# A change to a kernel

A Trainium2 kernel in Tile. Each change is traced through the code before it is run; then its result is given, and at the end why.

## The inputs

From the reference program:

~~~python
kernel_name = 'mk_conv_seq_d2_conv_nchw256_7e3a4a'
~~~

The reference program's inputs, by name, type and shape:

~~~text
x: float32 [2, 256, 64, 64]
L0_conv_mask: float32 [2, 1, 32, 32]
L0_conv_Wq: float32 [256, 256]
L0_conv_bq: float32 [256]
L0_conv_Wk: float32 [256, 256]
L0_conv_bk: float32 [256]
L0_conv_Wv: float32 [256, 256]
L0_conv_bv: float32 [256]
L0_conv_Wf: float32 [256, 512]
L0_conv_bf: float32 [256]
L1_conv_qkv_w: float32 [256, 768]
L1_conv_qkv_b: float32 [768]
L1_conv_out_w: float32 [256, 256]
L1_conv_out_b: float32 [256]
L1_conv_ca_w1: float32 [256, 64]
L1_conv_ca_b1: float32 [64]
L1_conv_ca_w2: float32 [64, 256]
L1_conv_ca_b2: float32 [256]
L1_conv_sa_w1: float32 [64, 4, 7, 7]
L1_conv_sa_b1: float32 [64]
L1_conv_bn1_g: float32 [64]
L1_conv_bn1_b: float32 [64]
L1_conv_bn1_m: float32 [64]
L1_conv_bn1_v: float32 [64]
L1_conv_sa_w2: float32 [256, 1, 7, 7]
L1_conv_sa_b2: float32 [256]
L1_conv_bn2_g: float32 [256]
L1_conv_bn2_b: float32 [256]
L1_conv_bn2_m: float32 [256]
L1_conv_bn2_v: float32 [256]
~~~

## The kernel

This version passes the check below. Parts that the changes do not touch are left out, as marked.

~~~python
import math
from collections import deque
from contextlib import ExitStack
import concourse.bass as bass
import concourse.tile as tile
from concourse import mybir
from concourse.masks import make_identity
from concourse._compat import with_exitstack
F32 = mybir.dt.float32
I32 = mybir.dt.int32
AF = mybir.ActivationFunctionType
ALU = mybir.AluOpType
AX = mybir.AxisListType
PSUM = bass.MemoryType.PSUM
B, C, H, W = 2, 256, 64, 64
N = H * W
P = 128
KC = C // P
CH = 512
NCHUNK = N // CH
HEADS0, HD0 = 8, 32
NPAIR = HEADS0 // 2
HG = 4
NMB = N // P
PB = 4
NPIECE = NMB // PB
AHEAD = 2
EB = 8
DN = 8
EARLY = 9
HEADS1, HD1 = 4, 64
WS = 8
NW = W // WS
CR = 64
KS, PAD = 7, 3
WP = W + 2 * PAD
RB = 30
BLOCKS = ((0, 0, 24), (17, 24, 40), (34, 40, 64))
HALVES = (slice(0, 64), slice(64, 128))
NG = C // 4
UG = 4
UQ = UG // 4
NU = NG // UG
UW = UG * KS
EPS = 1e-5
ROOM = 4 * len(BLOCKS) * UG * WP
SCALE0 = 1.0 / math.sqrt(HD0)
SAFE = 60.0
@with_exitstack
def conv_seq_kernel(ctx: ExitStack, tc: tile.TileContext, a, out):
    nc = tc.nc
    const = ctx.enter_context(tc.tile_pool(name="const", bufs=1))
    dram = ctx.enter_context(tc.tile_pool(name="dram", bufs=1, space=bass.MemoryType.DRAM))
    psum = ctx.enter_context(ExitStack())
    ps = {}
    def psum_layout(name, pairs, ones):
        psum.close()
        for k, n in (("pair", pairs), ("one", ones)):
            ps[k] = psum.enter_context(
                tc.tile_pool(name=f"ps{name}{k}", bufs=n, space=PSUM)
            )
    def psum2(name):
        return ps["pair"].tile([P, 2, CH], F32, tag="s", name=name)
    def psum1(name):
        return ps["one"].tile([P, CH], F32, tag="h", name=name)
    psum_layout("0", 3, 2)
    ident = const.tile([P, P], F32, name="ident")
    make_identity(nc, ident)
    ones = const.tile([P, P], F32, name="ones")
    nc.gpsimd.memset(ones, 1.0)
    headsum = const.tile([P, 32], F32, name="headsum")
# ... lines 72 to 74 left out
    keysum = const.tile([P, HEADS0, 4, HEADS0], F32, name="keysum")
# ... lines 76 to 78 left out
    foldsum = const.tile([P, 3, 4, HEADS0], F32, name="foldsum")
    nc.gpsimd.memset(foldsum, 0.0)
    for h in range(HEADS0):
        n, rows = (0, 32) if h < HG else (1 + (h - HG) // 2, 64)
        p = rows * (h % HG if h < HG else h % 2)
        nc.gpsimd.memset(foldsum[p : p + rows, n, :, h : h + 1], 1.0)
    foldsum = foldsum.rearrange("p n i h -> p n (i h)")
    xo = const.tile([P, KC, WS, WP], F32, name="xo")
    nc.gpsimd.memset(xo, 0.0)
    cbias1 = const.tile([P, NU], F32, name="cbias1")
    q_s = {
        (b, c): dram.tile([P, KC * CH], F32, name=f"qs_{b}_{c}")
        for b in range(B)
        for c in range(NCHUNK)
    }
    inv_s = {
        (b, c): dram.tile([HG, KC, 4, P], F32, name=f"invs_{b}_{c}")
        for b in range(B)
        for c in range(NCHUNK)
    }
    mask_s = dram.tile([B, NCHUNK, CH], F32, name="masks")
    x_s = dram.tile([B, len(BLOCKS), P, NG, WP], F32, name="xs")
    w_s = dram.tile([NU, P, 2 * 32 * UW], F32, name="ws")
    k_s, v_s = (
        {
            (b, g, p): dram.tile([P, PB * P], F32, name=f"{n}s_{b}_{g}_{p}")
# ... lines 105 to 111 left out
    def weight(name, shape, src):
        t = const.tile(shape, F32, name=name)
        pending.append((t, src))
        return t
    wf = weight("WfT", [P, 2 * KC, C], a["WfT"].rearrange("(k p) o -> p k o", p=P))
# ... lines 117 to 124 left out
    cb1 = const.tile([P, 1], F32, name="ca_b1")
    cw2 = const.tile([P, C], F32, name="ca_w2")
    for h in range(2):
        pending.append((cb1[64 * h : 64 * h + 64], a["ca_b1"]))
        pending.append((cw2[64 * h : 64 * h + 64], a["ca_w2"]))
    zero_s = dram.tile([P, 2 * 32 * UW], F32, name="zeros")
    r1_s = dram.tile([32 + 4, NU, UW], F32, name="r1s")
    r2_s = dram.tile([32 + 4, NU, 4, UW // 4], F32, name="r2s")
    def prepare(mk, cwp):
        h2 = H // 2
        m3s, mhs = [], []
        for b in range(B):
            m3 = mk.tile([h2, 3, h2 + 2], F32, tag="m3", name=f"m3_{b}")
# ... lines 138 to 144 left out
            nc.gpsimd.dma_start(m3[h2 - 1 : h2, 2, 1 : h2 + 1], a["mask"][b][h2 - 1 : h2, :])
            m3s.append(m3)
        rows = 32 + 4
        bn1 = cwp.tile([rows, NG, 5], F32, name="bn1")
# ... lines 149 to 151 left out
        raw1 = cwp.tile([rows, NG, KS], F32, name="raw1")
# ... lines 153 to 156 left out
        bj = cwp.tile([P, NU, 5], F32, name="bj")
# ... lines 158 to 160 left out
        bn2 = cwp.tile([rows, 2, 16, 10], F32, name="bn2")
# ... lines 162 to 170 left out
        raw2 = cwp.tile([rows, 16, 4, KS], F32, name="raw2")
# ... lines 172 to 177 left out
        m1 = cwp.tile([rows, NG, KS], F32, name="m1")
        nc.gpsimd.memset(m1, 0.0)
        m2 = cwp.tile([rows, NU, 4, UQ, KS], F32, name="m2")
        nc.gpsimd.memset(m2, 0.0)
        zero = cwp.tile([P, 2 * 32 * UW], F32, name="zero")
# ... lines 183 to 191 left out
        for b, m3 in enumerate(m3s):
            nc.vector.tensor_copy(m3[:, :, 0:1], m3[:, :, 1:2])
            nc.vector.tensor_copy(m3[:, :, h2 + 1 : h2 + 2], m3[:, :, h2 : h2 + 1])
            mid = mk.tile([h2, h2 + 2], F32, tag="mid", name=f"mid_{b}")
            nc.vector.tensor_scalar_mul(mid, m3[:, 1], 0.75)
            mv = mk.tile([h2, 2, h2 + 2], F32, tag="mv", name=f"mv_{b}")
            mh = mk.tile([h2, 2, h2, 2], F32, tag="mh", name=f"mh_{b}")
# ... lines 199 to 202 left out
            m75 = mk.tile([h2, 2, h2], F32, tag="m75", name=f"m75_{b}")
            nc.vector.tensor_scalar_mul(m75, mv[:, :, 1 : h2 + 1], 0.75)
            for o in range(2):
                nc.vector.scalar_tensor_tensor(
                    mh[:, :, :, o], mv[:, :, 2 * o : 2 * o + h2], 0.25, m75, ALU.mult, ALU.add
                )
            for c in range(NCHUNK):
                dst = mask_s[b, c].rearrange("(w r o x) -> o r w x", w=NW, r=4, o=2)
                for o in range(2):
# ... lines 212 to 229 left out
        ):
            g, beta, mean, var, cbias = (t[:, :, i] for i in range(5))
            sc, sh = (cwp.tile(list(g.shape), F32, name=name + i) for i in ("_sc", "_sh"))
            nc.vector.tensor_scalar_add(sc, var, EPS)
            norms.append((g, beta, mean, cbias, sc, sh))
        for n in norms:
            nc.scalar.activation(n[4], n[4], AF.Sqrt)
# ... lines 237 to 243 left out
        (sc1, _), (_, shj), (sc2, sh2) = (n[4:] for n in norms)
# ... lines 245 to 278 left out
    def spread(row, n):
        f = row.shape[-1]
        return row.rearrange("p u f -> u p f").to_broadcast([NU, n, f])
# ... lines 282 to 310 left out
    nm = const.tile([P, B * NCHUNK // 4], F32, name="nm")
    flag = const.tile([1, 1], I32, name="flag")
    warm = const.tile([1, 1], F32, name="warm")
    with (
        tc.tile_pool(name="mk", bufs=2) as mk,
        tc.tile_pool(name="w0", bufs=1) as w0,
        tc.tile_pool(name="st0", bufs=2) as st0,
        tc.tile_pool(name="x0", bufs=1) as x0,
        tc.tile_pool(name="cw", bufs=1) as cwp,
        tc.manual_schedule(),
    ):
        wqk = []
        for n in ("WqT", "WkT", "WvT"):
            t = w0.tile([P, KC, C], F32, name=n)
            nc.scalar.dma_start(t, a[n].rearrange("(k p) o -> p k o", p=P))
            wqk.append(t)
        wq, wk, wv = wqk
        bias = {}
        for n in ("bq", "bk"):
            t = w0.tile([P, KC], F32, name=n)
# ... lines 331 to 333 left out
            bias[n] = t
        chunks = [(b, c) for b in range(B) for c in range(NCHUNK)]
        xs0 = []
        def load_chunk():
            if len(xs0) == len(chunks):
                return
            b, c = chunks[len(xs0)]
            x = x0.tile([P, KC, CH], F32, name=f"x0_{b}_{c}")
            src = a["x"][b].rearrange("(k p) h w -> p k (h w)", p=P)
            nc.sync.dma_start(x, src[:, :, c * CH : (c + 1) * CH])
            xs0.append(x)
        def norms(i, tops):
            s = psum1(f"nrm_{i}")
            for n in range(2 * KC):
                s_ = s[32 * n : 32 * n + 32, 0 : CH // 4]
                nc.tensor.matmul(
                    s_, headsum, tops[:, n].rearrange("p c n -> p (c n)"), start=True, stop=True
                )
            nc.vector.tensor_reduce(nm[:, i : i + 1], s[:, 0 : CH // 4], AX.X, ALU.max)
        prepared = prepare(mk, cwp)
        next(prepared)
        for _ in range(3):
            load_chunk()
        last = None
        for i, (b, c) in enumerate(chunks):
            load_chunk()
            x = xs0[i]
            sq = st0.tile([P, 2 * KC, CH], F32, tag="sq", name=f"sq_{b}_{c}")
            if i % 4 == 0:
                tops = st0.tile([P, 2 * KC, 4, CH // 16], F32, tag="top16", name=f"top16_{i}")
            for n, w in (("q", wq), ("k", wk)):
# ... lines 365 to 377 left out
                t = st0.tile([P, KC, CH], F32, tag=n, name=f"{n}st_{b}_{c}")
                bt = bias["b" + n]
                for g in range(KC):
                    nc.scalar.activation(
                        t[:, g, :], s[:, g, :], AF.Identity, bias=bt[:, g : g + 1]
                    )
                nc.scalar.activation(sq[:, 0:KC] if n == "q" else sq[:, KC:], t, AF.Square)
                if n == "q":
                    nc.sync.dma_start(q_s[b, c], t.rearrange("p g n -> p (g n)"))
                else:
                    for g in range(KC):
                        nc.sync.dma_start(k_s[b, g, c], t[:, g, :])
            nc.vector.tensor_reduce(
                tops[:, :, i % 4], sq.rearrange("p g (n f) -> p g n f", f=16), AX.X, ALU.max
            )
            if i and i % 4 == 0:
                norms(i // 4 - 1, last)
            last = tops
# ... lines 396 to 399 left out
        top = w0.tile([P, 1], F32, name="top")
        for i, (b, c) in enumerate(chunks):
# ... lines 402 to 412 left out
            v = st0.tile([P, KC, 4, P], F32, tag="v", name=f"vst_{b}_{c}")
# ... lines 414 to 422 left out
            elif i == 1:
                nc.tensor.matmul(row[0:1, 0:P], top, ident, start=True, stop=True)
                qk2 = w0.tile([1, 2], F32, name="qk2")
                nc.vector.tensor_reduce(
                    qk2, row[0:1, 0:P].rearrange("p (i r) -> p i r", i=2), AX.X, ALU.max
                )
                prod = w0.tile([1, 1], F32, name="prod")
# ... lines 430 to 444 left out
        for _ in prepared:
            pass
    psum.close()
    def by_columns(out, weights, x, start, stop):
        for o in range(0, weights.shape[-1], 32):
            nc.tensor.matmul(
                out[o : o + 32], weights[:, o : o + 32], x, start=start, stop=stop
            )
    def pipeline(arm, shifted, pools):
        fp, xpool, gp, wp, avp, ctx_conv = pools
        cpool = ctx_conv.enter_context(tc.tile_pool(name=f"conv{arm}", bufs=1))
        ep = ctx_conv.enter_context(tc.tile_pool(name=f"e{arm}", bufs=EB))
        att = ExitStack()
        kvp = att.enter_context(tc.tile_pool(name=f"kv{arm}", bufs=AHEAD + 1))
        qp = att.enter_context(tc.tile_pool(name=f"q{arm}", bufs=2))
        psum_layout(f"att{arm}", 2, 3)
        slots = [
            (b, c, g, m)
            for b in range(B)
            for c in range(NCHUNK)
            for g in range(KC)
            for m in range(NMB)
        ]
        kts, vts, qts, xts, fts, mts, folds = {}, {}, {}, {}, {}, {}, {}
        es, acc, first, totals = {}, {}, {}, {}
        now = [0]
        later = deque()
        stages = deque()
        def at(delay, action):
            later.append((now[0] + delay, action))
        def load_piece(n):
            if n * PB >= len(slots):
                return
            b, c, g, m = slots[n * PB]
            p = m // PB
            nm_ = f"{arm}_{b}_{c}_{g}_{p}"
            k = kvp.tile([P, PB * P], F32, tag="k", name=f"k{nm_}")
            nc.sync.dma_start(k, k_s[b, g, p])
            v = kvp.tile([P, PB, P], F32, tag="v", name=f"v{nm_}")
            nc.sync.dma_start(v, v_s[b, g, p].rearrange("p (m d) -> p m d", m=PB))
            kts[b, c, g, p], vts[b, c, g, p] = k, v
        def load_q(b, c):
            q = qp.tile([P, KC, CH], F32, tag="q", name=f"q{arm}_{b}_{c}")
            nc.sync.dma_start(q, q_s[b, c].rearrange("p (g n) -> p g n", g=KC))
            qts[b, c] = q
        def load_x(b, c):
            x = xpool.tile([P, KC, CH], F32, tag="x", name=f"x{arm}_{b}_{c}")
            src = a["x"][b].rearrange("(k p) h w -> p k (h w)", p=P)
            nc.sync.dma_start(x, src[:, :, c * CH : (c + 1) * CH])
            xts[b, c] = x
            mc = gp.tile([P, CH], F32, tag="mc", name=f"mc{arm}_{b}_{c}")
            nc.sync.dma_start(mc, mask_s[b, c].partition_broadcast(P))
            mts[b, c] = mc
        def row_max(b, c, g):
            q = qts[b, c]
            mx = gp.tile([P, 4, HG, NCHUNK], F32, tag="mx", name=f"mx{arm}_{b}_{c}_{g}")
            for p in range(NPIECE):
                k = kvp.tile([P, PB * P], F32, tag="k", name=f"kx{arm}_{b}_{c}_{g}_{p}")
                nc.sync.dma_start(k, k_s[b, g, p])
                for nb in range(4):
                    for hh in range(2):
                        s = psum2(f"s1{arm}_{b}_{c}_{g}_{nb}_{p}_{hh}")
                        for h in range(2):
                            j = 2 * hh + h
                            r = slice(32 * j, 32 * j + 32)
                            nc.tensor.matmul(
                                s[:, h, :],
                                q[r, g, nb * P : (nb + 1) * P],
                                k[r, :],
                                start=True,
                                stop=True,
                            )
                        nc.vector.tensor_reduce(
                            mx[:, nb, 2 * hh : 2 * hh + 2, p], s, AX.X, ALU.max
                        )
            neg = gp.tile([P, 4, HG], F32, tag="neg", name=f"neg{arm}_{b}_{c}_{g}")
            nc.vector.tensor_reduce(neg, mx, AX.X, ALU.max, negate=True)
            rows = gp.tile([P, CH], F32, tag="rows", name=f"rows{arm}_{b}_{c}_{g}")
            for j in range(HG):
                s = psum2(f"sh{arm}_{b}_{c}_{g}_{j}")
                r = slice(32 * j, 32 * j + 1)
                for nb in range(4):
                    nc.tensor.matmul(
                        s[r, 0, nb * P : (nb + 1) * P],
                        neg[:, nb, j : j + 1],
                        ident,
                        start=True,
                        stop=True,
                    )
                nc.vector.tensor_copy(rows[r, :], s[r, 0, :])
            return rows
        shift = [None]
        def scores(i):
            b, c, g, m = slots[i]
            if shifted and m == 0:
                shift[0] = row_max(b, c, g)
            k, q = kts[b, c, g, m // PB], qts[b, c]
# ... lines 542 to 546 left out
            for j in range(HG):
                r = slice(32 * j, 32 * j + 32)
                for o in HALVES:
                    nc.tensor.matmul(
                        heads[j][o], k[r, cols][:, o], q[r, g, :], start=True, stop=not shifted
                    )
            if shifted:
                for j in range(HG):
                    r = slice(32 * j, 32 * j + 1)
                    for o in HALVES:
                        nc.tensor.matmul(
                            heads[j][o], ones[r, o], shift[0][r, :], start=False, stop=True
                        )
            e = es[i] = ep.tile([P, HG, CH], F32, tag="e", name=f"e{arm}_{i}")
            def exp(tile, h):
                nc.scalar.activation(e[:, h, :], tile, AF.Exp, scale=SCALE0)
            for part in parts[:-1]:
                exp(*part)
            return lambda: exp(*parts[-1])
        def fold(total, b, c, g):
            if g == 0:
                t = cpool.tile([P, 2 * 32 * UW], F32, tag="w0", name=f"fold{arm}_{b}_{c}")
                folds[b, c] = [t[:, n * CH : (n + 1) * CH] for n in range(3)]
            rows = 32 * (g + 1)
            for k in range(P // rows):
                for h in range(HG):
                    dst = folds[b, c][0 if g == 0 else 1 + h // 2]
                    p = rows * (h if g == 0 else h % 2)
                    nc.gpsimd.dma_start(
                        dst[p : p + rows],
                        total[rows * k : rows * k + rows, h, :],
                        accum_op=ALU.add if k else ALU.bypass,
                    )
        def products(i):
            b, c, g, m = slots[i]
            chains = 1 if (b, c) == (B - 1, NCHUNK - 1) else 2
            folded = (b, c) < (B - 1, NCHUNK - 2)
            if m == 0:
                acc[0] = avp.tile([P, CH], F32, tag="av", name=f"av{arm}_{i}")
                acc[1] = ep.tile([P, HG, CH], F32, tag="sum", name=f"sum{arm}_{i}", bufs=3)
                totals[b, c, g] = acc[1]
                if chains == 2:
                    room = cpool.tile([P, ROOM], F32, tag="room", name=f"odd{arm}_{i}")
# ... lines 590 to 595 left out
                nc.tensor.matmul(av[r, :], v[:, m % PB, r], e[:, j, :], start=start, stop=stop)
            e = es.pop(i)
            if m < chains:
                first[m] = e
            else:
                total = acc[1 + m % chains]
                nc.vector.tensor_add(total, first.pop(m % chains, total), e)
            if stop and chains == 2:
                nc.vector.tensor_add(acc[1], acc[1], acc[2])
            if stop:
                if g == 0:
                    fts[b, c] = fp.tile([P, KC, CH], F32, tag="f", name=f"f{arm}_{b}_{c}")
                f = fts[b, c]
                nc.scalar.copy(f[:, g, :], av)
                if folded:
                    fold(totals.pop((b, c, g)), b, c, g)
                if g == 0:
                    return
                both = [] if folded else [totals.pop((b, c, gg)) for gg in range(KC)]
                parts = folds.pop((b, c), [])
                inv = fp.tile([P, P], F32, tag="inv", name=f"inv{arm}_{i}")
                rd = fp.tile([P, KC, 4, P], F32, tag="rd", name=f"rd{arm}_{i}")
                def denominators():
                    s = psum2(f"dn{arm}_{i}")
                    terms = [
                        (keysum[:, h].rearrange("p i h -> p (i h)"), both[h // HG][:, h % HG, :])
                        for h in range(HEADS0 if both else 0)
                    ]
                    terms += [(foldsum[:, n], part) for n, part in enumerate(parts)]
                    for n, (weights, x) in enumerate(terms):
                        for q in range(4):
                            r = slice(32 * q, 32 * q + 32)
                            nc.tensor.matmul(
                                s[r, 0, 0:P],
                                weights,
                                x[:, q * P : (q + 1) * P],
                                start=(n == 0),
                                stop=(n == len(terms) - 1),
                            )
                    nc.scalar.copy(inv, s[:, 0, 0:P])
                def store_inv(engines):
                    for q in range(4):
                        engines[q % len(engines)].dma_start(
                            inv_s[b, c][:, :, q].rearrange("h g n -> g h n"),
                            inv[32 * q : 32 * q + HEADS0],
                        )
                def spread(engines):
                    for h in range(HG):
                        engines[h % len(engines)].dma_start(
                            rd[32 * h : 32 * h + 32].rearrange("p g q n -> p (g q n)"),
                            inv_s[b, c][h].rearrange("g q n -> (g q n)").partition_broadcast(32),
                        )
                late = EB + 1 if (b, c) == (0, 0) else 0
                wait = DN + 2 * folded
                at(wait, denominators)
                at(wait + 1, lambda: nc.vector.reciprocal(inv, inv))
                queues = (nc.gpsimd,)
                if (b, c) == (B - 1, NCHUNK - 1):
                    queues = (nc.sync, nc.gpsimd)
                at(wait + 1, lambda: store_inv(queues))
                at(wait + 1, lambda: spread(queues))
                at(wait + 7 + late, lambda: nc.vector.tensor_mul(f, f, rd.rearrange("p g q n -> p g (q n)")))
        def stage(b, c):
            x, f = xts.pop((b, c)), fts.pop((b, c))
            tag = f"{arm}_{b}_{c}"
            mc = mts.pop((b, c))
            s = psum2(f"hy{tag}")
            t = gp.tile([P, KC, CH], F32, tag="t", name=f"t{tag}")
            x1 = gp.tile([P, KC, CH], F32, tag="x1", name=f"x1{tag}")
            xw = [x[:, kc, :].rearrange("p (r w c) -> p w r c", r=WS, w=NW) for kc in range(KC)]
            for half in range(2):
                for oc in range(KC):
                    for kc in range(KC * half, KC * half + KC):
                        by_columns(
                            s[:, oc, :],
                            wf[:, kc, oc * P : (oc + 1) * P],
                            f[:, kc - KC, :] if half else xw[kc],
                            start=(kc == 0),
                            stop=(kc == 2 * KC - 1),
                        )
            for oc in range(KC):
                nc.scalar.activation(
                    t[:, oc, :], s[:, oc, :], AF.Identity, bias=bf[:, oc : oc + 1]
                )
            for oc in range(KC):
                nc.vector.tensor_mul(t[:, oc, :], t[:, oc, :], mc)
                win = "p (w r c) -> p w r c"
                nc.vector.tensor_add(
                    x1[:, oc, :].rearrange(win, w=NW, r=WS),
                    t[:, oc, :].rearrange(win, w=NW, r=WS),
                    xw[oc],
                )
            nxt = (b, c + 1) if c + 1 < NCHUNK else (b + 1, 0)
            if nxt[0] < B:
                load_x(*nxt)
            yield True
            half = CH // 2
            toks = [slice(half * h, half * h + half) for h in range(2)]
            s = psum2(f"ca1{tag}")
            for kc in range(KC):
                for h in range(2):
                    by_columns(
                        s[64 * h : 64 * h + 64, 0, 0:half],
                        cw1[:, kc, :],
                        x1[:, kc, toks[h]],
                        start=(kc == 0),
                        stop=(kc == KC - 1),
                    )
            gt = gp.tile([P, half], F32, tag="g", name=f"g{tag}")
            nc.scalar.activation(gt, s[:, 0, 0:half], AF.Relu, bias=cb1)
            yield
            s = psum2(f"ca2{tag}")
            for oc in range(KC):
                for h in range(2):
                    r = slice(64 * h, 64 * h + 64)
                    nc.tensor.matmul(
                        s[:, h, half * oc : half * oc + half],
                        cw2[r, oc * P : (oc + 1) * P],
                        gt[r, :],
                        start=True,
                        stop=True,
                    )
            t = gp.tile([P, KC, CH], F32, tag="t", name=f"sg{tag}")
            for oc in range(KC):
                nc.scalar.activation(
                    t[:, oc, :].rearrange("p (h n) -> p h n", h=2),
                    s[:, :, half * oc : half * oc + half],
                    AF.Tanh,
                    bias=cb2[:, oc : oc + 1],
                    scale=0.5,
                )
            u = wp.tile([P, KC, CH], F32, tag="u", name=f"u{tag}")
            nc.vector.scalar_tensor_tensor(u, t, 1.0, x1, ALU.add, ALU.mult)
            yield True
            qks, es_, mxs, sums = [], [], [], []
            def project(hc):
                s = psum2(f"qk{tag}_{hc}")
                for j in range(2):
                    o = (KC * j + hc) * P
                    for kc in range(KC):
                        by_columns(
                            s[:, j, :],
                            wqkv[:, kc, o : o + P],
                            u[:, kc, :],
                            start=(kc == 0),
                            stop=(kc == KC - 1),
                        )
                return s
            def project_out(hc, s):
                qk = wp.tile([P, 2, CH], F32, tag=f"qk{hc}", name=f"qk{tag}_{hc}")
                for j in range(2):
                    n = KC * j + hc
                    nc.scalar.activation(
                        qk[:, j, :],
                        s[:, j, :],
                        AF.Identity,
                        bias=bqkv[:, n : n + 1],
                        scale=0.5 * HD1**-0.5 if j == 0 else 0.5,
                    )
                qks.append(qk)
            def window_scores(hc):
                qk = qks[hc]
                s = psum2(f"sc{tag}_{hc}")
                for t in range(4):
                    for w in range(2):
                        for h in range(2):
                            r = slice(64 * h, 64 * h + 64)
                            p = 64 * ((w + t) % 2)
                            tok = slice(t * P + 64 * w, t * P + 64 * w + 64)
                            nc.tensor.matmul(
                                s[p : p + 64, h, 64 * t : 64 * t + 64],
                                qk[r, 0, tok],
                                qk[r, 1, tok],
                                start=True,
                                stop=True,
                            )
                e = wp.tile([P, 8, 64], F32, tag=f"ew{hc}", name=f"ew{tag}_{hc}")
                nc.scalar.copy(
                    e.rearrange("p (h n) k -> p h (n k)", h=2), s[:, :, 0 : 4 * 64]
                )
                mx = gp.tile([P, 8], F32, tag=f"mxw{hc}", name=f"mxw{tag}_{hc}")
                nc.vector.tensor_reduce(mx, e, AX.X, ALU.max, negate=True)
                es_.append(e)
                mxs.append(mx)
            def window_exp(hc):
                e, mx = es_[hc], mxs[hc]
                rs = gp.tile([P, 8], F32, tag=f"rsw{hc}", name=f"rsw{tag}_{hc}")
                for n in range(8):
                    nc.scalar.activation(
                        e[:, n, :],
                        e[:, n, :],
                        AF.Exp,
                        bias=mx[:, n : n + 1],
                        accum_out=rs[:, n : n + 1],
                    )
                sums.append(rs)
            def normalise(hc):
                e, rs = es_[hc], sums[hc]
                nc.vector.reciprocal(rs, rs)
                nc.vector.tensor_mul(e, e, rs.unsqueeze(2).to_broadcast([P, 8, 64]))
            project_out(0, project(0))
            yield True
            window_scores(0)
            yield
            s = project(1)
            window_exp(0)
            project_out(1, s)
            yield True
            window_scores(1)
            normalise(0)
            yield
            v = wp.tile([P, 4, C], F32, tag="vw", name=f"vw{tag}")
            s = psum2(f"vw{tag}")
            sv = s.rearrange("p a (t o) -> p (a t) o", t=2)
            for t in range(4):
                for kc in range(KC):
                    by_columns(
                        sv[:, t, :],
                        u[:, kc, t * P : (t + 1) * P],
                        wqkv[:, kc, 2 * C : 3 * C],
                        start=(kc == 0),
# ... lines 817 to 819 left out
            nc.scalar.copy(v, sv)
            yield True
            normalise(1)
            yield
            s = psum2(f"pt{tag}")
            st = s.rearrange("p a (t c h q) -> p a t c h q", t=2, c=KC, h=2)
            for hc in range(KC):
                for h in range(2):
                    for tt in range(2):
                        for odd in range(2):
                            for w in range(2):
                                r = slice(64 * w, 64 * w + 64)
                                p = 64 * ((w + odd) % 2)
                                nc.tensor.matmul(
                                    st[r, odd, tt, hc, h, :],
                                    es_[hc][p : p + 64, 4 * h + 2 * tt + odd, :],
                                    ident[p : p + 64, p : p + 64],
                                    start=True,
                                    stop=True,
                                )
            pt = wp.tile([P, 2, 2, KC, 2, 64], F32, tag="pt", name=f"pt{tag}")
            nc.scalar.copy(pt, st)
            yield True
            s = psum2(f"o{tag}")
            o = s.rearrange("p w (a t q) -> p w a t q", a=KC, t=4)
            for hc in range(2):
                for t in range(4):
                    for w in range(2):
                        for h in range(2):
                            n = 2 * hc + h
                            r = slice(64 * w, 64 * w + 64)
                            nc.tensor.matmul(
                                o[64 * h : 64 * h + 64, w, hc, t, :],
                                v[r, t, n * HD1 : (n + 1) * HD1],
                                pt[r, t % 2, t // 2, hc, h, :],
                                start=True,
                                stop=True,
                            )
            ots = []
            for kc in range(KC):
                ot = wp.tile([P, CH], F32, tag=f"ew{kc}", name=f"ot{tag}_{kc}")
                ots.append(ot)
                nc.scalar.activation(
                    ot.rearrange("p (t w q) -> p w t q", t=4, w=2),
# ... lines 864 to 866 left out
                )
            yield True
            s = psum2(f"op{tag}")
            y = gp.tile([P, KC, CH], F32, tag="t", name=f"y{tag}")
# ... lines 871 to 882 left out
            for oc in range(KC):
# ... lines 884 to 888 left out
                for n, (x0, _, _) in enumerate(BLOCKS):
# ... lines 890 to 892 left out
                    for h in range(2):
                        q = 2 * oc + h
                        p = 32 * q + 1 - x0
                        eng = nc.sync if h == 1 and (b, c) == (B - 1, NCHUNK - 1) else nc.gpsimd
                        eng.dma_start(
                            x_s[b, n, p + r0 : p + r1].rearrange("r g w -> g r w"),
                            xo[64 * h : 64 * h + 64, oc, r0 - WS * c : r1 - WS * c, :],
                        )
        items = [(u, (0,)) for u in range(EARLY)] + [(u, (1,)) for u in range(2, EARLY)]
        items += [(u, (0, 1)) for u in range(EARLY, NU - 1)]
        items += [(NU - 1, (0,)), (NU - 1, (1,)), (1, (1,)), (0, (1,))]
        staged, held = [], deque()
        def convolve():
            nb = len(BLOCKS)
            early, xcs, ycs = [], [], []
            room = cpool.tile([P, ROOM], F32, tag="room", name=f"xe{arm}")
            room = room.rearrange("p (k n g w) -> p k n g w", k=4, n=nb, g=UG)
            for k in range(4):
                early.append(room[:, k])
            for k in range(2):
                t = cpool.tile([P, B * nb, WP], F32, name=f"yc{arm}{k}")
                nc.gpsimd.memset(t, 0.0)
                ycs.append(t)
            xs, ws, ys = {}, {}, {}
            weights = deque([*range(1, NU), 1])
            dst = out.rearrange("b (g i) r w -> b i r g w", i=4)
            def load_w(u):
                if u >= NU:
                    return
                n = 2 * 32 * UW
                if u == 0:
                    t = cpool.tile([P, n], F32, tag="w0", name=f"w{arm}{u}")
                else:
                    t = ep.tile([P, HG, CH], F32, tag="e", name=f"w{arm}{u}")
                    t = t.rearrange("p h n -> p (h n)")[:, 0:n]
                nc.sync.dma_start(t, w_s[u])
                ws[u] = t
            def load_x(k):
                u, images = items[k]
                x = xs[k] = early[k % 4] if k < EARLY else xcs[(k - EARLY) % len(xcs)]
                for i, b in enumerate(images):
                    nc.sync.dma_start(
                        x[:, nb * i : nb * i + nb].rearrange("p n g w -> p n (g w)"),
                        x_s[b, :, :, UG * u : UG * u + UG, :].rearrange("n p g w -> p n (g w)"),
                    )
            def load_rows(k):
                while len(xs) < min(k + 1, len(items)) and (
                    staged or B - 1 not in items[len(xs)][1]
                ):
                    load_x(len(xs))
# ... lines 943 to 950 left out
                    for j in range(4):
                        nc.tensor.matmul(
                            s[32 * j : 32 * j + 32, 0 : n * W],
                            w[:, j, d, :],
                            xs[k][:, 0:n, j, d : d + W],
                            start=(d == 0),
                            stop=(d == KS - 1),
                        )
                y = ys[k] = ycs[k % 2]
                nc.scalar.activation(
                    y[:, 0:n, PAD : PAD + W],
                    s[:, 0 : n * W].rearrange("p (n x) -> p n x", x=W),
                    AF.Relu,
                    bias=cbias1[:, u : u + 1],
                )
            def conv2(k):
                u, images = items[k]
                n = nb * len(images)
                y = ys.pop(k)
                w = ws[u][:, 32 * UW :].rearrange("p (m d) -> p d m", d=KS)
                tiles = [psum2(f"c2{arm}{k}_{hh}") for hh in range(2)]
                for d in range(KS):
                    for j in range(4):
                        r = slice(32 * j, 32 * j + 32)
                        for o in HALVES:
                            nc.tensor.matmul(
                                tiles[j // 2][o, j % 2, 0 : n * W],
                                w[r, d, o],
                                y[r, 0:n, d : d + W],
                                start=(d == 0),
                                stop=(d == KS - 1),
                            )
                zs = []
                for m in range(len(images)):
                    z = pool.tile([P, 4, nb * W], F32, tag="z", name=f"z{arm}{k}_{m}", bufs=4)
                    for hh in range(2):
                        nc.scalar.activation(
                            z[:, 2 * hh : 2 * hh + 2, :],
                            tiles[hh][:, :, m * nb * W : (m + 1) * nb * W],
                            AF.Tanh,
                            scale=0.5,
                        )
                    nc.scalar.activation(z, z, AF.Copy, bias=0.25, scale=0.25)
                    zs.append(z.rearrange("p j (n x) -> p j n x", x=W))
                while held:
                    held.popleft()()
                return zs
            def gate(k, zs):
                u, images = items[k]
                for m in range(len(images)):
                    x = xs[k][:, nb * m : nb * m + nb, :, PAD : PAD + W]
                    nc.vector.tensor_mul(zs[m], zs[m], x.rearrange("p n g x -> p g n x"))
            def store(k, zs):
                u, images = items[k]
                engines = (nc.gpsimd, nc.gpsimd, nc.sync)
                if k == len(items) - 1:
                    engines = (nc.scalar, nc.sync)
                elif k == len(items) - 2:
                    engines = (nc.scalar, nc.sync, nc.sync)
                elif k == len(items) - 3:
                    engines = (nc.gpsimd, nc.sync, nc.sync)
                elif len(images) == 2:
                    engines = (nc.gpsimd, nc.sync)
                stores = 0
                for m, b in enumerate(images):
                    for n, (x0, r0, r1) in enumerate(BLOCKS):
                        for i in range(4):
                            p = 32 * i + 1 - x0
                            stores += 1
                            args = (
                                dst[b, i, r0:r1, UG * u : UG * u + UG, :],
                                zs[m][p + r0 : p + r1, :, n, :],
                            )
                            eng = engines[stores % len(engines)]
                            if eng is nc.scalar:
                                held.append(lambda a=args: nc.scalar.dma_start(*a))
                            else:
                                eng.dma_start(*args)
                if k == len(items) - 1:
                    while held:
                        held.popleft()()
            def more():
                if staged and not xcs:
                    for n in range(3):
                        t = ep.tile([P, HG, CH], F32, tag="sum", name=f"xl{arm}{n}", bufs=3)
                        t = t.rearrange("p h n -> p (h n)")[:, 0 : B * nb * UG * WP]
                        xcs.append(t.rearrange("p (n g w) -> p n g w", n=B * nb, g=UG, w=WP))
                    xcs.append(pool.tile([P, B * nb, UG, WP], F32, name=f"xl{arm}3"))
                    for n in (2, 0):
                        xcs.append(room[:, n : n + 2].rearrange("p k n g w -> p (k n) g w"))
                    load_rows(EARLY)
                return bool(xcs)
            load_rows(3)
            load_w(0)
            pool = yield
            for _ in range(4):
                load_w(weights.popleft())
            conv1(0)
            yield
            for k, (u, images) in enumerate(items):
                while len(xs) <= k + 1 < len(items):
                    if not more():
                        yield
                conv1(k + 1)
                yield
                more()
                z = conv2(k)
                yield
                more()
                gate(k, z)
                if xcs:
                    load_rows(min(len(xs) + (k >= EARLY - 1), k + len(xcs)))
                elif k + 4 < EARLY:
                    load_rows(k + 4)
                store(k, z)
                if weights and (weights[0] <= 1 + EB or k >= EARLY + 4):
                    load_w(weights.popleft())
        def run_later():
            for _ in range(len(later)):
                due, action = later.popleft()
                if due <= now[0]:
                    action()
                else:
                    later.append((due, action))
        def run_stages():
            while stages:
                waits = next(stages[0], stages)
                if waits is not stages:
                    return waits
                stages.popleft()
        banded = bands()
        nc.scalar.activation(warm, ones[0:1, 0:1], AF.Exp)
        load_q(0, 0)
        for n in range(AHEAD):
            load_piece(n)
        load_x(0, 0)
        for i in range(2):
            scores(i)()
        for i, (b, c, g, m) in enumerate(slots):
            now[0] = i
            if (b, c, g, m) == (B - 1, NCHUNK - 1, 0, 12):
                for _ in banded:
                    pass
                conv = convolve()
                next(conv)
            if m % PB == 0:
                load_piece(i // PB + AHEAD)
            if g == KC - 1 and m == 0:
                nxt = (b, c + 1) if c + 1 < NCHUNK else (b + 1, 0)
                if nxt[0] < B:
                    load_q(*nxt)
            rest = scores(i + 2) if i + 2 < len(slots) else None
            products(i)
            if rest:
                rest()
            if g == KC - 1 and m == NMB - 1:
                late = EB + 4 if (b, c) == (0, 0) else 0
                at(DN + 8 + ((b, c) < (B - 1, NCHUNK - 2)) + late, lambda b=b, c=c: stages.append(stage(b, c)))
            run_later()
            if i % 5 == 1:
                next(banded, None)
            if i % 4 == 0:
                run_stages()
        psum.close()
        att.close()
        psum_layout(f"conv{arm}", 3, 1)
        conv.send(att.enter_context(tc.tile_pool(name=f"late{arm}", bufs=1)))
        next(conv)
        while later:
            now[0] += 1
            run_later()
            if len(slots) + DN <= now[0] <= len(slots) + DN + 2:
                next(conv)
        while stages:
            if run_stages():
                next(conv)
        staged.append(True)
        for _ in conv:
            pass
        psum.close()
        att.close()
    def arm(name, shifted):
        with (
            tc.tile_pool(name=f"f{name}", bufs=1) as fp,
            tc.tile_pool(name=f"x{name}", bufs=1) as xpool,
            tc.tile_pool(name=f"g{name}", bufs=1) as gp,
            tc.tile_pool(name=f"w{name}", bufs=1) as wp,
            tc.tile_pool(name=f"av{name}", bufs=1, space=PSUM) as avp,
            ExitStack() as ctx_conv,
            tc.manual_schedule(),
        ):
            pipeline(name, shifted, (fp, xpool, gp, wp, avp, ctx_conv))
    safe = nc.values_load(flag[0:1, 0:1], min_val=0, max_val=1)
    with tc.If(safe > 0) as cond:
        arm("a", False)
    with cond.Else():
        arm("b", True)
def _layout(inputs):
    import numpy as np
    t = {k: np.asarray(v) for k, v in inputs.items()}
    l0 = {k[len("L0_conv_") :]: v for k, v in t.items() if k.startswith("L0_conv_")}
    l1 = {k[len("L1_conv_") :]: v for k, v in t.items() if k.startswith("L1_conv_")}
    def cols(v):
        return v.reshape(-1, P).T
    def pairs(v):
        return v.reshape(NPAIR, 2, HD0).transpose(1, 2, 0)
    def shuffled(v):
        v = v.reshape((CR, 2, 2) + v.shape[1:])
        return np.moveaxis(v, (2, 0, 1), (0, 1, 2)).reshape((P, 2) + v.shape[3:])
    bn1 = np.stack([l1[n] for n in ("bn1_g", "bn1_b", "bn1_m", "bn1_v", "sa_b1")], 1)
    bn2 = np.stack([shuffled(l1[n]) for n in ("bn2_g", "bn2_b", "bn2_m", "bn2_v", "sa_b2")], 1)
    arrays = {
        "x": t["x"],
        "mask": l0["mask"][:, 0],
        "WqT": l0["Wq"].T,
        "WkT": l0["Wk"].T,
        "WvT": l0["Wv"].T,
        "WfT": l0["Wf"].T,
        "bq": pairs(l0["bq"]),
        "bk": pairs(l0["bk"]),
        "bv": cols(l0["bv"]),
        "bf": cols(l0["bf"]),
        "qkv_w": l1["qkv_w"],
        "qkv_b": cols(l1["qkv_b"]),
        "out_w": l1["out_w"],
        "out_b": cols(l1["out_b"]),
        "ca_w1": l1["ca_w1"],
        "ca_b1": l1["ca_b1"][:, None],
        "ca_w2": l1["ca_w2"],
        "ca_b2": cols(l1["ca_b2"]),
        "sa_w1": shuffled(l1["sa_w1"].reshape(C, KS * KS)),
        "sa_w2": shuffled(l1["sa_w2"].reshape(C, KS * KS)),
        "bn1": bn1[:, :, None],
        "bn2": bn2,
    }
    return {k: np.ascontiguousarray(v) for k, v in arrays.items()}
def kernel(**inputs):
    import concourse.bacc as bacc
    from concourse.bass_utils import run_bass_kernel_spmd
    arrays = _layout(inputs)
    nc = bacc.Bacc("TRN2", target_bir_lowering=False, num_devices=1)
    aps = {
        k: nc.dram_tensor(f"in_{k}_dram", v.shape, mybir.dt.from_np(v.dtype), kind="ExternalInput").ap()
        for k, v in arrays.items()
    }
    out = nc.dram_tensor("out_0_dram", (B, C, H, W), F32, kind="ExternalOutput").ap()
    with tile.TileContext(nc) as tc:
        conv_seq_kernel(tc, aps, out)
    r = run_bass_kernel_spmd(nc, [{f"in_{k}_dram": v for k, v in arrays.items()}], core_ids=[0])
    return r.results[0]["out_0_dram"]
~~~

## The check

Each version is built for the chip and then run in the instruction-level simulator with its race detector on. The run must end, and the outputs must be finite and agree with the reference within bounds. A version can fail by a data race, a semaphore race, a deadlock, NaN or inf, wrong values, a read of memory that it has not written, or a refusal by the build. The simulator fills memory that was never written with NaN and refuses most reads of bytes that still belong to an earlier tile. Tile gives a tile its slot at its first write; tiles of one tag take their slots in the order in which the code first writes them, while other ready work may be reordered; a deadlock over slots is found when the kernel is built.

## Change 1, to the kernel above

~~~diff
--- before.py
+++ after.py
@@ -703,7 +703,7 @@
                     )
             gt = gp.tile([P, half], F32, tag="g", name=f"g{tag}")
             nc.scalar.activation(gt, s[:, 0, 0:half], AF.Relu, bias=cb1)
-            yield
+            yield True
             s = psum2(f"ca2{tag}")
             for oc in range(KC):
                 for h in range(2):
@@ -1058,13 +1058,19 @@
                 yield
                 more()
                 gate(k, z)
+                if k == 0:
+                    first = z
+                    continue
                 if xcs:
                     load_rows(min(len(xs) + (k >= EARLY - 1), k + len(xcs)))
                 elif k + 4 < EARLY:
                     load_rows(k + 4)
+                if k == 1:
+                    store(0, first)
                 store(k, z)
-                if weights and (weights[0] <= 1 + EB or k >= EARLY + 4):
-                    load_w(weights.popleft())
+                for _ in range(1 + (k <= 2)):
+                    if weights and (weights[0] <= 1 + EB or k >= EARLY + 4):
+                        load_w(weights.popleft())
         def run_later():
             for _ in range(len(later)):
                 due, action = later.popleft()
@@ -1105,7 +1111,7 @@
                 rest()
             if g == KC - 1 and m == NMB - 1:
                 late = EB + 4 if (b, c) == (0, 0) else 0
-                at(DN + 8 + ((b, c) < (B - 1, NCHUNK - 2)) + late, lambda b=b, c=c: stages.append(stage(b, c)))
+                at(DN + 8 + 5 * ((b, c) < (B - 1, NCHUNK - 2)) + late, lambda b=b, c=c: stages.append(stage(b, c)))
             run_later()
             if i % 5 == 1:
                 next(banded, None)
~~~

### Trace

**Step 1. The hunks.**
- Hunk 1, in `stage`: the `yield` after the `gt` activation becomes `yield True`. It touches only the count of `next(conv)` calls in the tail.
- Hunk 2, in `convolve`: item 0 no longer reaches `load_rows`, `store` and `load_w`. It keeps `first = z`, stores it at k = 1, and loads two weights at k = 1 and k = 2. It touches tag "z" (4 slots), tag "e" (8 slots), the `early` rooms and the DMA queues.
- Hunk 3, in the main loop: the delay before `stage(b, c)` goes from DN + 8 + 1 to DN + 8 + 5 for all chunks but the last two. It touches how long tiles "f", "x", "mc" and "rd" stay alive; `fp`, `xpool` and `gp` have `bufs=1`.

**Step 2. Hunk 1, the extra True.** In the main loop the result of `run_stages()` is dropped, so nothing changes there. In the tail, `if run_stages(): next(conv)` advances the convolution once more per stage. Does a PSUM tile stay open across that yield? The `ca1` pair is read by `nc.scalar.activation(gt, s[:, 0, 0:half], ...)` before the yield, and `ca2` takes a new pair after it, so none is held. Can the generator run too far? Items 0 to 8 are image 0. For k + 1 = 9, `load_rows` refuses image 1 until `staged`, and `if not more(): yield` idles. That bounds it.

**Step 3. Hunk 2, the name and the z slots.** Is `first` confused with the dict `first` of `pipeline`? The assignment sits inside `convolve`, so it is local there; `products` still sees the dict. At k = 0, `first` gets the list of one z tile (already gated). At k = 1, `store(0, first)` reads `items[0]` and `first[0]`. At that point z tiles 0 and 1 are live, out of `bufs=4`. `held` receives entries only where `engines` holds `nc.scalar`, which are the last two items, so it plays no part. Written before it is read; nothing is wrong.

**Step 4. Hunk 2, rows.** `load_rows(3)` gives `xs` 0..3. Formerly k = 0 loaded row 4; now k = 1 calls `load_rows(5)`, which loads 4 into `early[0]` and 5 into `early[1]`. Both `gate(0)` and `gate(1)` precede it in the code, and they are the last readers of those rooms. `conv1(4)` is issued at k = 3, after the load. At k = 2, row 6 goes to `early[2]`, as before. The row schedule holds.

**Step 5. Hunk 2, weights.** NU = 16. Weight 0 is in "w0"; 1..4 are loaded after `pool = yield`. New order: k = 1 loads 5 and 6, k = 2 loads 7 and 8, k = 3 loads 9 (9 <= 1 + EB), then nothing until k = 13. Weights 1..8 fill eight "e" slots; weight 9 takes the slot of weight 1, whose last reader for now is `conv2(1)`, at k = 1. Formerly weight 9 came at k = 4. Weight 5 is needed by `conv1(5)` at k = 4. From k = 13 the deque has the same head as before, so later trips are unchanged.

**Step 6. Hunk 3, numbers.** A chunk has KC * NMB = 2 * 32 = 64 slots. Chunk (0, 0) ends at i = 63, and `now[0] = i` there. Typical chunk ending at e: the stage is due at e + 8 + 8 + 5 = e + 21, which is divisible by 4 (for e = 127, 148), so `run_stages()` runs its first part in the same trip. Formerly it was e + 17. For (0, 0), `late = EB + 4` = 12, so the due trip is 63 + 33 = 96, formerly 63 + 29 = 92. Both are multiples of 4.

Does the normalising multiply still precede it? For (0, 0) it is due at wait + 7 + late = 10 + 7 + 9 = 26, i = 89. For others it is e + 17. Yes in both cases.

**Step 7. Hunk 3, when is the next f written?** In `products`, on `stop` with g == 0: `fts[b, c] = fp.tile([P, KC, CH], F32, tag="f", ...)`, then `nc.scalar.copy(f[:, g, :], av)`. The line that sets `stop` is left out, but it closes a group of 32 m values. For chunk (0, 1), g = 0 covers slots 64..95, so this first write is in trip i = 95. Typical chunk: e + 32, while the stage reads at e + 21, so 11 trips of margin. For chunk (0, 0): write at 95, last read of the old f in the first part of `stage(0, 0)` at i = 96:
`f[:, kc - KC, :] if half else xw[kc]`, a TensorE matmul. The old code issued that at 92, before 95. The new code issues it one trip after the write that needs its slot.

**Step 8. Is there another slot for f?** `tc.tile_pool(name=f"f{name}", bufs=1) as fp`: one slot for tag "f". The tile of (0, 1) takes its slot at its first write, the `nc.scalar.copy` of trip 95, and that can go only when every access of f(0, 0) is done, the matmuls of trip 96 included.

**Step 9. Can TensorE reach those matmuls?** Trip 96 calls `products(96)` before `run_later()` and `run_stages()`. Slot 96 has m = 0, so `acc[0] = avp.tile([P, CH], F32, tag="av", ...)` asks for a new av; `avp` is also `bufs=1`. The old av is read by exactly the copy `nc.scalar.copy(f[:, g, :], av)` of trip 95. So:
- the ScalarE copy of 95 waits for the stage matmuls of 96 (slot "f");
- these sit behind the av matmul of `products(96)` in TensorE's written order; the Trainium skill's TensorE page says matmuls start and complete in program order;
- that av matmul waits for the slot "av", freed by the ScalarE copy of 95.

The chain closes on itself. The arms are under `tc.manual_schedule()`, which points to the written order being kept. Might reordering pull the stage matmuls ahead? Those matmuls are created after `products(96)` and `scores(98)`. The exps of trip 95 onward (the last part of `scores(97)`, all of `scores(98)`) also queue behind the stuck copy in ScalarE's written order. Only a reordering of the stage matmuls ahead of `products(96)` could escape, and the written order gives no support for that.

**Step 10. Other tiles under hunk 3.** x and mc are loaded for the next chunk inside `stage` after their last reads (`load_x(*nxt)`), so they follow the stage. For rd and inv, the next writers are the denominators of (0, 1), due at 127 + 10, far after 96. Only f is overtaken. The same code is built for arm "b" too, so both arms hold the same cycle.

**Step 11. Weighing.** Hunks 1 and 2 trace clean. Hunk 3 ignores that `late` already spends 12 trips on chunk (0, 0): 33 exceeds the 32 trips until the single "f" slot is wanted. The cycle does not depend on data or timing. The forecast is a deadlock over slots, found at build. The doubt left is whether the scheduler could issue the stage matmuls early.

Verdict before the run: it deadlocks (chance of passing: 6 in 100).

### Result

The version deadlocked.

~~~text
DeadlockException: Deadlock detected!
Tile fa_0_1_3298 (needed by I-3299, InstTensorCopy from kernel.py::609) is waiting for a slot of tag 'f' of pool 'fa' (bufs=1); all of that tag's slots are held by fa_0_0_1881.
Tile xa_0_1_3388 (needed by I-3389, InstDMACopy from kernel.py::493) is waiting for a slot of tag 'x' of pool 'xa' (bufs=1); all of that tag's slots are held by xa_0_0_1168.
Tile ava_96_3338 (needed by I-3341, InstMatmult from kernel.py::596) is waiting for a slot of tag 'av' of pool 'ava' (bufs=1); all of that tag's slots are held by ava_64_2613.
If the tiles on a line above must be live at the same time, raise bufs= for their tag or give some of them another tag.
  line 1203, in kernel: with tile.TileContext(nc) as tc:
~~~

## Trying a fix

Steps 7 to 9 found it: fa_0_1_3298 is the f written in trip 95, ava_96_3338 the av of trip 96; xa_0_1_3388 waits behind stage(0, 0). A repair must bring trip 96 back to 92, past the multiply at 89. Trimming `late` there spares the other chunks' longer delay.

~~~diff
--- before.py
+++ after.py
@@ -1111,5 +1111,5 @@
                 rest()
             if g == KC - 1 and m == NMB - 1:
-                late = EB + 4 if (b, c) == (0, 0) else 0
+                late = EB if (b, c) == (0, 0) else 0
                 at(DN + 8 + 5 * ((b, c) < (B - 1, NCHUNK - 2)) + late, lambda b=b, c=c: stages.append(stage(b, c)))
             run_later()
~~~

Chunk (0, 0) now becomes due at 63 + 8 + 8 + 5 + 8 = 92, a multiple of 4, so the last matmuls on its f precede the copy of trip 95 and follow the multiply of 89. Other chunks keep e + 21 against e + 32. No tile is added. The risk left is a fault in hunks 1 and 2, which the build never reached; the row rooms, the weights and the four z slots recount clean. Chance of passing: 93 in 100.

The patched version passed the check.

The pass confirms that trip 92 for chunk (0, 0) removes the cycle; it does not prove hunks 1 and 2 singly, and the patched version was not run on a chip. The patch cures the fault and gives up only the 4 extra trips for chunk (0, 0). The try's "must" is too strong: a second "f" slot, which was not tried, would also let the copy of trip 95 go ahead, at the price of space. "Other chunks keep e + 21" is false for the last two, which are due at e + 16.

## Why change 1 failed

The rule is Tile's: a tile takes its slot at its first write, and tiles of one tag are first written in code order, so where the new tile needs the slot of the old one, the last reader of the old tile must be able to run without anything that waits for the new one. With one "f" slot, a reader written after the next write deadlocks when, as here, it stands in its engine's order behind an instruction that waits for that write. In the unchanged kernel the delay of 29 trips protected these lines.

On a chip. The build stops while the instructions are being ordered, so no program exists and nothing reaches a chip.

The trace in hindsight. The forecast was right. Steps 7 to 9 decided it, and the weight and row schedules recounted in steps 4 and 5 hold.

Step 10 is false in "rd and inv, the next writers are the denominators of (0, 1), due at 127 + 10": `denominators` writes only inv, at 137, while rd is written by `spread`, due at wait + 1, so 138. Step 1 is false in naming "rd" among the tiles whose life hunk 3 touches: the stage does not read rd, and its last reader is the multiply due at `wait + 7 + late`, which the hunk leaves alone. Step 6's "For others it is e + 17" does not hold for the last two chunks: they are not folded, so their multiply is due at e + 15, ahead of their stage, which is due at e + 16. The conclusions stand.

The result settles step 9's doubt about reordering: the stage matmuls were not pulled ahead. Step 7 rested on the left-out `stop` line, and the message's copy bears it out. The patched version's pass shows that no second fault was hidden behind this one in the check.

To carry over. When a delay in a hand-written schedule grows, add up the total for every special case that already carries its own extra delay, and compare each sum with the trip in which a later tile first needs the slot of a tile that the delayed reader still reads; with `bufs=1` that is the next tile of the tag. If the reader comes later, check that nothing it waits for, its engine's order included, waits for that slot.
